# A change to a kernel

A Trainium2 kernel in Tile. Each change is traced through the code before it is run; then its result is given, and at the end why.

## The inputs

From the reference program:

~~~python
kernel_name = 'mk_xattn_ffn_d2_seqx_r8_1f17cd'
~~~

The reference program's inputs, by name, type and shape:

~~~text
x: float32 [8, 128, 512]
ctx_4096: float32 [8, 128, 512]
mask_1x1xSxS2_ff0: float32 [1, 1, 128, 128]
L0_xattn_Wq: float32 [512, 512]
L0_xattn_bq: float32 [512]
L0_xattn_Wk: float32 [512, 512]
L0_xattn_bk: float32 [512]
L0_ffn_W: float32 [512, 512]
L0_ffn_b: float32 [512]
L0_ffn_A: float32 [64, 512]
L0_ffn_B: float32 [512, 64]
L0_ffn_gate_w: float32 [4, 512]
L0_ffn_gate_b: float32 [4]
L1_xattn_q_proj_w: float32 [4096, 512]
L1_xattn_k_proj_w: float32 [1024, 512]
L1_xattn_v_proj_w: float32 [1024, 512]
L1_xattn_o_proj_w: float32 [512, 4096]
L1_xattn_q_norm_w: float32 [128]
L1_xattn_k_norm_w: float32 [128]
L1_ffn_gate_w: int32 [512, 1792]
L1_ffn_gate_z: int32 [4, 1792]
L1_ffn_gate_s: float32 [4, 1792]
L1_ffn_up_w: int32 [512, 1792]
L1_ffn_up_z: int32 [4, 1792]
L1_ffn_up_s: float32 [4, 1792]
L1_ffn_down_w: int32 [1792, 512]
L1_ffn_down_z: int32 [14, 512]
L1_ffn_down_s: float32 [14, 512]
~~~

## The kernel

This version passes the check below. Parts that the changes do not touch are left out, as marked.

~~~python
import math
from contextlib import ExitStack, nullcontext
import concourse.bass as bass
import concourse.tile as tile
from concourse import mybir
from concourse.masks import make_identity
from concourse._compat import with_exitstack
F32 = mybir.dt.float32
F32R = mybir.dt.float32r
I32 = mybir.dt.int32
AF = mybir.ActivationFunctionType
ALU = mybir.AluOpType
AX = mybir.AxisListType
PSUM = bass.MemoryType.PSUM
P = 128
D = 512
KT = D // P
NB = 8
HB = 4
TOK = HB * P
NG = 8
NREP = 4
HD = 128
SQ = 32
NQ = P // SQ
IC = 1792
NI = IC // P
LN_EPS = 1e-5
RMS_EPS = 1e-5
def f32(ap):
    return ap.bitcast(F32)
@with_exitstack
def tile_layers(ctx: ExitStack, tc: tile.TileContext, t, out: bass.AP):
    nc = tc.nc
    def pool(stack, name, bufs, space=None, side="left"):
        kw = {"side": side}
        if space is not None:
            kw["space"] = space
        return stack.enter_context(tc.tile_pool(name=name, bufs=bufs, reuse_waits="tile", **kw))
    const = pool(ctx, "const", 1)
    stage = pool(ctx, "stage", 3)
    small = pool(ctx, "small", 3)
    big = pool(ctx, "big", 2)
    dram = ctx.enter_context(tc.tile_pool(name="dram", bufs=1, space=bass.MemoryType.DRAM))
# ... lines 45 to 48 left out
    def split_pool(h, lo, src):
        nc.gpsimd.tensor_scalar(h, src, 1.0, 1.0, ALU.mult, ALU.mult)
        nc.gpsimd.tensor_tensor(lo, src, f32(h), ALU.subtract)
    def split_fast(h, lo, src):
        nc.scalar.copy(h, src)
        nc.vector.tensor_tensor(lo, src, f32(h), ALU.subtract)
    def split_both(h, lo, src):
        nc.scalar.copy(h, src)
        nc.gpsimd.tensor_tensor(lo, src, f32(h), ALU.subtract)
    def load_split(dram_ap, h, lo, split, n=D):
        s = stage.tile([P, D], F32, name="wstage")
        nc.sync.dma_start(s[:, :n], dram_ap)
        split(h, lo, s[:, :n])
    def mm3(o, ah, al, bh, bl, start, stop):
        nc.tensor.matmul(o, ah, bl, start=start, stop=False)
        nc.tensor.matmul(o, ah, bh, start=False, stop=False)
        nc.tensor.matmul(o, al, bh, start=False, stop=stop)
    def layernorm_stats(x, keep=None):
        st = small.tile([P, 6], F32, name="bnst")
        nc.vector.bn_stats(st, x)
        mv, rstd = keep or (small.tile([P, 2], F32, name="mv"), small.tile([P, 1], F32, name="rstd"))
        nc.vector.bn_aggr(mv, st)
        nc.gpsimd.tensor_scalar(rstd, mv[:, 1:2], 1.0, LN_EPS, ALU.mult, ALU.add)
        nc.gpsimd.tensor_tensor(rstd, rstd, nhalf[:, 0:1], ALU.pow)
        return mv, rstd
    def layernorm_x(x, stats=None):
        mv, rstd = stats or layernorm_stats(x)
        xn = stage.tile([P, D], F32, name="xn", bufs=2)
        nc.vector.tensor_scalar(xn, x, mv[:, 0:1], rstd, ALU.subtract, ALU.mult)
        return xn
    def layernorm_t(xn, nh, nl, cols, ps_tr, extra=None):
        tp = ps_tr.tile([P, KT, P], F32, name="tr")
        for k in range(KT):
            nc.tensor.transpose(tp[:, k, :], xn[:, k * P : (k + 1) * P], ident)
        if nh is not None:
            layernorm_cut(tp, nh, nl, cols, extra)
        return tp
    def layernorm_cut(tp, nh, nl, cols, extra=None):
        nc.scalar.copy(nh[:, :, cols], tp)
        nc.vector.tensor_tensor(nl[:, :, cols], tp, f32(nh[:, :, cols]), ALU.subtract)
        if extra is not None:
            nc.scalar.copy(extra[:, :, cols], tp)
    def layernorm_T(hf, ps_tr, extra=None, keep=None):
        nh = big.tile([P, KT, TOK], F32R, name="xnT_h")
        nl = big.tile([P, KT, TOK], F32R, name="xnT_l")
        for b in range(HB):
            st = keep and layernorm_stats(xs[hf][:, b, :], keep(b))
            layernorm_t(layernorm_x(xs[hf][:, b, :], st), nh, nl, slice(b * P, (b + 1) * P), ps_tr, extra)
        return nh, nl
    xs = [const.tile([P, HB, D], F32, name=f"xs{hf}") for hf in range(2)]
# ... lines 99 to 101 left out
    kvp = pool(skv, "kvp", 2, side="right")
    s0 = ctx.enter_context(ExitStack())
    w0 = pool(s0, "w0", 1)
    l0 = pool(s0, "l0", 1)
    cTh = [cpool.tile([P, KT, TOK], F32R, name=f"cT_h{hf}") for hf in range(2)]
    cTl = [cpool.tile([P, KT, TOK], F32R, name=f"cT_l{hf}") for hf in range(2)]
    ps_kv = pool(skv, "ps_kv", 3, PSUM, "right")
    sln = skv.enter_context(ExitStack())
    ps_tr = pool(sln, "ps_tr", 2, PSUM, "right")
    ps_s = pool(s0, "ps_s", 1, PSUM)
    ps_mm = pool(s0, "ps_mm", 2, PSUM)
    wts = {}
    def tile_w0(nm):
        wts[nm] = tuple(
            w0.tile([P, KT, D], F32R, name=("wkf0_" if nm == "WkT" else "wq0_") + p) for p in "hl"
        )
    tile_w0("WqT")
    tile_w0("WkT")
    mvk = w0.tile([P, NB, 2], F32, name="mvk")
    rsk = w0.tile([P, NB], F32, name="rsk")
    vcol = w0.tile([P, KT], F32, name="vcol")
    ucol = w0.tile([P, KT], F32, name="ucol")
    usum = w0.tile([P, 1], F32, name="usum")
    trow = w0.tile([P, NB], F32, name="trow")
    def load_w0(nm, split):
        h, lo = wts[nm]
        for k in range(KT):
# ... lines 129 to 137 stand in the diff
            ps = ps_mm.tile([P, TOK], F32, name="mm")
            cols = slice(j * P, (j + 1) * P)
            for k in range(KT):
                mm3(
                    ps, w[0][:, k, cols], w[1][:, k, cols], src[0][:, k, :], src[1][:, k, :],
# ... lines 143 to 180 stand in the diff
        nc.gpsimd.tensor_tensor(trow[:, bs], trow[:, bs], rsk[:, bs], ALU.mult)
        sp = ps_s.tile([P, HB, P], F32, name="s")
        for b in range(HB):
            cols = slice(b * P, (b + 1) * P)
            for j in range(KT):
                nc.tensor.matmul(
                    sp[:, b, :], qT[:, j, cols], kT[:, j, cols], start=(j == 0), stop=(j == KT - 1)
                )
        nm = small.tile([P, HB], F32, name="nm")
        nc.vector.tensor_reduce(nm, sp, AX.X, ALU.max, negate=True)
        nms = l0.tile([P, HB], F32, name="nms")
        nc.vector.tensor_tensor(nms, nm, trow[:, bs], ALU.subtract)
        nc.vector.tensor_tensor(nms, nms, trow[:, bs], ALU.add)
        nc.vector.tensor_scalar(nms, nms, scale0, None, ALU.mult)
        pr = l0.tile([P, HB, P], F32, name="p0")
        sm = small.tile([P, HB], F32, name="sm")
        for b in range(HB):
            nc.scalar.activation(
                pr[:, b, :], sp[:, b, :], AF.Exp, bias=nms[:, b : b + 1], scale=scale0,
                accum_out=sm[:, b : b + 1],
# ... lines 201 to 203 left out
        yield
        tp = ps_tr.tile([P, HB, P], F32, name="tr")
        for b in range(HB):
            nc.tensor.transpose(tp[:, b, :], pr[:, b, :], ident)
        pTh = l0.tile([P, HB, P], F32R, name="p0T")
        pTl = l0.tile([P, HB, P], F32, name="p0").bitcast(F32R)
        nc.scalar.copy(pTh, tp)
        nc.vector.tensor_tensor(pTl, tp, f32(pTh), ALU.subtract)
        for b in range(HB):
            ch, cl = (l0.tile([P, D], F32R, name=f"cn_{p}", bufs=1) for p in "hl")
            load_split(t["ctx"][hf * HB + b], ch, cl, split_pool)
            ps = ps_mm.tile([P, D], F32, name="mm")
            mm3(ps, pTh[:, b, :], pTl[:, b, :], ch, cl, True, True)
            nc.vector.scalar_tensor_tensor(
                xt[:, b, :], ps, rs[:, b : b + 1], xt[:, b, :], ALU.mult, ALU.add
            )
        yield
        xf = l0.tile([P, KT, TOK], F32, name="qx", bufs=2)
        nh, nl = layernorm_T(hf, ps_tr, xf)
        for b in range(HB):
            nc.gpsimd.tensor_tensor(xt[:, b, :], xt[:, b, :], b0, ALU.add)
        yield
        agp = ps_s.tile([P, HB, P], F32, name="s")
        for b in range(HB):
# ... lines 228 to 234 stand in the diff
            gs, agp[:, :, 64:68], gb.unsqueeze(1).to_broadcast([P, HB, 4]), ALU.add
        )
        gm = l0.tile([P, HB], F32, name="gm")
        nc.vector.tensor_reduce(gm, gs, AX.X, ALU.max)
        ge = l0.tile([P, HB, 4], F32, name="ge")
        nc.vector.tensor_tensor(ge, gs, gm.unsqueeze(2).to_broadcast([P, HB, 4]), ALU.subtract)
        nc.scalar.activation(ge, ge, AF.Exp)
        gsum = l0.tile([P, HB], F32, name="gsum")
        nc.vector.tensor_reduce(gsum, ge, AX.X, ALU.add)
        nc.vector.reciprocal(gsum, gsum)
        nc.vector.tensor_tensor(ge, ge, gsum.unsqueeze(2).to_broadcast([P, HB, 4]), ALU.mult)
        top = l0.tile([P, HB], F32, name="top")
        nc.vector.tensor_reduce(top, ge, AX.X, ALU.max)
        rtop = l0.tile([P, HB], F32, name="rtop")
        nc.vector.reciprocal(rtop, top)
        fac = l0.tile([P, HB, 4], F32, name="fac")
        nc.vector.tensor_tensor(fac[:, :, 0], top, rtop, ALU.mult)
        hi = l0.tile([P, HB, 4], F32, name="ghi")
        lo_ = l0.tile([P, HB, 4], F32, name="glo")
# ... lines 254 to 260 left out
        nc.vector.tensor_tensor(
            fac[:, :, 1:4], fac[:, :, 1:4], fac[:, :, 0:1].to_broadcast([P, HB, 3]), ALU.mult
        )
        hm = l0.tile([P, HB, P], F32, name="p0")
        for j, (a, z) in enumerate(((0, 8), (8, 16), (16, 32), (32, 64))):
            nc.vector.tensor_tensor(
                hm[:, :, 64 + a : 64 + z], agp[:, :, a:z], fac[:, :, j : j + 1].to_broadcast([P, HB, z - a]),
                ALU.mult,
            )
        nc.scalar.copy(hm[:, :, 0:64].bitcast(F32R), hm[:, :, 64:128])
        nc.vector.tensor_tensor(
            hm[:, :, 64:128].bitcast(F32R), hm[:, :, 64:128], hm[:, :, 0:64], ALU.subtract
        )
        yield
        tp = ps_tr.tile([P, HB, P], F32, name="tr")
        for b in range(HB):
            nc.tensor.transpose(tp[:, b, :], hm[:, b, :], ident)
        hmT = l0.tile([P, HB, P], F32R, name="p0T")
        nc.scalar.copy(hmT, tp)
        wh, wl = wts["WT"]
        for b in range(HB):
            cols = slice(b * P, (b + 1) * P)
            ps = ps_mm.tile([P, D], F32, name="mm")
            for k in range(KT):
                mm3(ps, nh[:, k, cols], nl[:, k, cols], wh[:, k, :], wl[:, k, :], k == 0, False)
# ... lines 286 to 345 stand in the diff
        r = small.tile([P, 4], F32, name="rr" + kind)
        nc.gpsimd.tensor_tensor(r[:, :n], ms[:, :n], nhalf[:, :n], ALU.pow)
# ... lines 348 to 356 stand in the diff
            kT_d[g, hf] = dram.tile([P, NQ, HB * SQ], F32, name=f"kT_d{g}_{hf}")
            v_d[g, hf] = dram.tile([2, P, HB * HD], F32, name=f"v_d{g}_{hf}")
    kvw, kvo = {}, {}
    def kv_load(g):
        wst = kvw[g] = kvp.tile([P, KT, 2 * HD], F32, name="wkv", bufs=1)
        nc.sync.dma_start(wst, t["kvT"][g].rearrange("(k p) n -> p k n", p=P))
    def kv_cut(g):
        wst = kvw[g]
# ... lines 365 to 371 stand in the diff
                kvp.tile([P, HB, HD], F32, name="kn", bufs=1),
                kvp.tile([P, HB, HD], F32R, name="vh"),
# ... lines 374 to 398 stand in the diff
        nc.sync.dma_start(v_d[g, hf][0], f32(vh).rearrange("p b d -> p (b d)"))
        nc.sync.dma_start(v_d[g, hf][1], f32(vl).rearrange("p b d -> p (b d)"))
        kb = kvp.tile([P, NQ, HB, SQ], F32, name="kT", bufs=1)
        nc.vector.transpose(
            kb.rearrange("p j b a -> p b j a"), kn.rearrange("p b (j c) -> p b j c", c=SQ)
        )
        nc.sync.dma_start(kT_d[g, hf], kb.rearrange("p j b a -> p j (b a)"))
    def kv_group(g):
        kv_load(g)
        kv_cut(g)
        for hf in range(2):
# ... lines 410 to 416 stand in the diff
    su_sb = const.tile([P, NI, KT], F32, name="su_sb")
    sd_sb = const.tile([P, KT, NI], F32, name="sd_sb")
    l1s = ctx.enter_context(ExitStack())
    pst = pool(l1s, "pst", 5)
    pk = pool(l1s, "pk", 2)
    wk = pool(l1s, "wk", 2)
    pwq = pool(l1s, "pwq", 7)
    pv = pool(l1s, "pv", 2)
    ppr = pool(l1s, "ppr", 2)
    mask_sb = wk.tile([P, NQ, P], F32, name="mask_sb", bufs=1)
    MS = ("gate", "up", "down")
    zc = wk.tile([P, len(MS), NI, D // SQ], F32, name="zc", bufs=1)
    ps_q = pool(l1s, "ps_q", 2, PSUM)
    blocks = [(g, hf) for g in range(NG - 2) for hf in range(2)]
    blocks += [(NG - 2, 0), (NG - 1, 0), (NG - 1, 1), (NG - 2, 1)]
    wsets, wset = [], []
    for j, (g, hf) in enumerate(blocks):
        if j == 0 or blocks[j - 1][0] != g:
            wsets.append((g, HB * j))
        wset.append(len(wsets) - 1)
    NU = NG * NB
    xn1 = []
    wq, wo, kTt, vht, vlt = ({} for _ in range(5))
    qps, qss, rqs, qbs, pbs, q_d, p_d, qTs, sps, nms, sms, prs, tps, pTs, avs, aTs, pos = ({} for _ in range(17))
    staged, ready = {}, {}
    def load_dma(kind, v, k):
# ... lines 443 to 446 left out
        else:
            src = t["opT"][(g * NREP + k) * HD : (g * NREP + k + 1) * HD, :]
        nc.sync.dma_start(w, src)
    def wo_tiles(v):
        return tuple(pwo.tile([P, D], F32R, name=f"wo{v % 2}_{p}") for p in "hl")
    def load_cut(kind, v, k):
        if (kind, v, k) in ready:
            h, lo = ready[kind, v, k]
        else:
            h, lo = wo_tiles(v) if kind == "o" else (pwq.tile([P, D], F32R, name=f"wq_{p}") for p in "hl")
        src = staged.pop((kind, v, k))
        nc.scalar.copy(h, src)
        (nc.gpsimd if v else nc.vector).tensor_tensor(lo, src, f32(h), ALU.subtract)
        (wq if kind == "q" else wo)[v, k] = (h, lo)
    def k_load(g, hf):
        kTt[g, hf] = pk.tile([P, NQ, HB, SQ], F32, name="kT")
# ... lines 463 to 465 left out
    def v_load(g, hf):
        for i, (d, p) in enumerate(((vht, "h"), (vlt, "l"))):
            d[g, hf] = pv.tile([P, HB, HD], F32R, name=f"v{p}")
# ... lines 469 to 471 left out
    def q_mm(u, ks):
        j, i = divmod(u, HB)
        v, cols = wset[j], slice(i * P, (i + 1) * P)
        nh, nl = xn1[blocks[j][1]]
        if ks[0] == 0:
            qps[u] = ps_q.tile([P, D], F32, name="mm")
        for k in ks:
            mm3(qps[u], nh[:, k, cols], nl[:, k, cols], *wq[v, k], k == 0, k == KT - 1)
    def q_ssq(u):
        ssq = qss[u] = small.tile([P, NREP], F32, name="qssq")
        for r in range(NREP):
            junk = wk.tile([P, HD], F32, name="junkq", bufs=1)
            nc.scalar.activation(
                junk, qps[u][:, r * HD : (r + 1) * HD], AF.Square, accum_out=ssq[:, r : r + 1]
# ... lines 486 to 488 left out
    def q_turn(u):
        q = wk.tile([P, NREP, HD], F32, name="q", bufs=1)
        nc.vector.tensor_tensor(
            q, qps.pop(u).rearrange("p (r d) -> p r d", d=HD),
            rqs.pop(u).unsqueeze(2).to_broadcast([P, NREP, HD]), ALU.mult,
        )
        qb = qbs[u] = wk.tile([P, NQ, NREP, SQ], F32, name="qb", bufs=1)
# ... lines 496 to 498 left out
    def write(src, name):
        d = dram.tile([P, NQ, NREP * SQ], F32, name=name)
# ... lines 501 to 506 left out
    def q_read(u):
        qTs[u] = wk.tile([P, NQ, NREP * SQ], F32, name="qT", bufs=6)
        read(qTs[u], q_d[u])
    def s_mm(u):
        j, i = divmod(u, HB)
        sp = sps[u] = ps_s.tile([P, NQ, P], F32, name="s")
# ... lines 513 to 516 left out
    def s_max(u):
        sp = sps[u]
        nc.vector.tensor_tensor(sp, sp, mask_sb, ALU.add)
        nms[u] = small.tile([P, NQ], F32, name="nm")
        nc.vector.tensor_reduce(nms[u], sp, AX.X, ALU.max, negate=True)
    def s_exp(u):
        pr = prs[u] = ppr.tile([P, NQ, P], F32, name="pr")
        sm = sms[u] = small.tile([P, NQ], F32, name="sm")
        for r in range(NQ):
            nc.scalar.activation(
                pr[:, r, :], sps[u][:, r, :], AF.Exp, bias=nms[u][:, r : r + 1], accum_out=sm[:, r : r + 1]
            )
    def s_norm(u):
# ... lines 530 to 532 left out
        nc.gpsimd.tensor_tensor(pr, pr, rs.unsqueeze(2).to_broadcast([P, NQ, P]), ALU.mult)
    def p_turn(u):
        pb = pbs[u] = wk.tile([P, NQ, NQ, SQ], F32, name="pb", bufs=1)
# ... lines 536 to 543 left out
    def p_cut(u):
        ph, pl = pTs[u] = tuple(pat.tile([P, NREP, P], F32R, name=f"pT_{p}") for p in "hl")
        nc.scalar.copy(ph, tps[u])
        nc.gpsimd.tensor_tensor(pl, tps[u], f32(ph), ALU.subtract)
    def av_mm(u):
        j, i = divmod(u, HB)
        av = avs[u] = ps_o.tile([P, NQ, P], F32, name="o")
        vh, vl = vht[blocks[j]][:, i, :], vlt[blocks[j]][:, i, :]
        ph, pl = pTs[u]
        nc.tensor.matmul(av, vl, ph, start=True, stop=False)
        nc.tensor.matmul(av, vh, ph, start=False, stop=False)
        nc.tensor.matmul(av, vh, pl, start=False, stop=True)
    def av_hi(u):
        aTs[u] = tuple(pat.tile([P, NREP, P], F32R, name=f"aT_{p}") for p in "hl")
# ... lines 558 to 563 left out
    def o_mm(u):
# ... lines 565 to 567 left out
        for r in range(NREP):
            wh, wl = wo[wset[j], r]
# ... lines 570 to 581 left out
        wi = staged[m, c] = wk.tile([P, NREP, P], F32, name="qT", bufs=6).bitcast(I32).rearrange("p r c -> p (r c)")
# ... lines 583 to 602 left out
    def early_unit(m, g, c):
        i = len(fill)
        p, n = {"q": (ps_q, "mm"), "s": (ps_s, "s"), "t": (ps_tr, "tr"), "o": (ps_o, "o")}[BANKS[-1 - i]]
        ps = p.tile([P, D], F32, name=n)
# ... lines 607 to 616 left out
            et[m, c, g] = wk.tile([P, NREP, P], F32, name="qT", bufs=6).rearrange("p r c -> p (r c)")
# ... lines 618 to 626 left out
        if g == KT - 1:
            nextS.append((m, c))
    def early_sum(m, c):
        nc.gpsimd.tensor_tensor(et[m, c, 0], et[m, c, 0], et[m, c, 2], ALU.add)
    def early_tanh(c):
        early[c] = fth.tile([P, TOK], F32, name="the")
        nc.scalar.activation(early[c], et["gate", c, 0], AF.Tanh, scale=0.5)
    def early_gate(c):
        nc.vector.scalar_tensor_tensor(early[c], early[c], 1.0, et["gate", c, 0], ALU.add, ALU.mult)
    def early_up(c):
        nc.vector.scalar_tensor_tensor(early[c], early[c], 0.5, et["up", c, 0], ALU.mult, ALU.mult)
    def first_o(k):
        nc.scalar.copy(wo[0, k][0], staged["o", 0, k])
    def first_rest(k):
        h, lo = wo[0, k]
        (nc.vector if k in (1, 2) else nc.gpsimd).tensor_tensor(lo, staged.pop(("o", 0, k)), f32(h), ALU.subtract)
    tasks = {}
    def at(n, kind, fn, *a):
        tasks.setdefault((n, kind), []).append((fn, a))
    cuts = {("q", 1): (-6, -5, -4, 0), ("q", 8): (45, 48, 51, 52), ("o", 6): (44, 45, 46, 47), ("o", 7): (48, 49, 50, 51)}
    order = []
    for v, (g, u0) in enumerate(wsets[1:], 1):
        for kind, n0 in (("q", u0 - 11), ("o", u0 - 7)):
            order += [(n, kind, v, k) for k, n in enumerate(cuts.get((kind, v), range(n0, n0 + KT)))]
    for n, kind, v, k in sorted(order):
# ... lines 652 to 657 left out
    for j, (g, hf) in enumerate(blocks[1:], 1):
        at(HB * j - 6, "load", k_load, g, hf)
        at(HB * j - 5, "load", v_load, g, hf)
    for i in range(3 * NI):
# ... lines 662 to 688 left out
    def fillers(count):
        for _ in range(count):
            early_unit(*fill.pop(0))
    def norm_stats(b):
        xst[b] = layernorm_stats(xs[b // HB][:, b % HB, :])
    def norm_x(b):
        xnb[b] = layernorm_x(xs[b // HB][:, b % HB, :], xst[b])
    def norm_turn(b):
        hf, i = divmod(b, HB)
        if i == 0:
            xn2[hf] = tuple(big.tile([P, KT, TOK], F32R, name=f"xnT_{p}") for p in "hl")
        xnb[b] = layernorm_t(xnb[b], None, None, None, ps_tr)
    def norm_cut(b):
        hf, i = divmod(b, HB)
        layernorm_cut(xnb[b], *xn2[hf], slice(i * P, (i + 1) * P))
# ... lines 704 to 709 left out
    ROUND = HEAD + [
        (6, q_rms), (1, p_cut),
        (3, s_mm), (7, q_mm, range(KT)), "cut", (3, s_max), (3, s_exp), (6, q_turn), (6, q_write), (3, s_norm),
        (7, q_ssq), "sub", (0, o_mm), (1, av_mm), (3, p_turn), (3, p_write), "kv", "kvout", (0, o_add),
    ]
    ENTRY = [
        (5, q_read), (2, p_read), "load", "int", "store", "kv0", (0, av_cut), (1, p_cut), (6, q_rms),
        (3, s_mm), (7, q_mm, range(KT)), "cut", (3, s_max), (3, s_exp), (6, q_turn), (6, q_write),
        "cut1", (3, s_norm), "cut2", "sub", (0, o_mm), (1, av_mm), (1, av_hi), (7, q_ssq), (3, p_turn), (3, p_write), "kv",
# ... lines 719 to 737 left out
    def round_(n):
        seq = ROUND
        if n in (-2, -1):
            seq = ENTRY
        if n >= NU - 3 * HB:
            seq = LN
        if n >= NU - 7:
            seq = LATE
            at(n, "fill0", fillers, 0 if n == NU - 7 else 3)
            at(n, "fill1", fillers, 4 if n == NU - 7 else 1)
        if n > NU - HB:
            seq = LAST
        for it in seq:
            if callable(it):
                it()
            elif isinstance(it, str):
                for fn, a in tasks.get((n, it), []):
                    fn(*a)
            elif it[1] in (norm_stats, norm_x, norm_turn, norm_cut):
                if n + it[0] in norms:
# ... lines 758 to 766 stand in the diff
        nc.sync.dma_start(zc[i * SQ : (i + 1) * SQ].bitcast(I32).rearrange("p m c b -> p (m c b)"), t["zc"])
    nc.vector.tensor_copy(zc, zc.bitcast(I32))
    xn1.extend(layernorm_T(hf, ps_tr) for hf in range(2))
    sln.close()
    ps_s = pool(l1s, "ps_s1", 2, PSUM)
    for k in range(KT):
        load_cut("q", 0, k)
    for r in range(NREP):
        nc.sync.dma_start(mask_sb[r * SQ : (r + 1) * SQ], t["mask"].rearrange("(i a) c -> a i c", a=SQ))
    for g in range(4, NG - 2):
        kv_group(g)
    k_load(*blocks[0])
    v_load(*blocks[0])
    kv_load(NG - 2)
    kv_cut(NG - 2)
    kv_load(NG - 1)
    with tc.manual_schedule():
        for n, parts in zip(range(-7, -2), ((0, 1, 2), (3,), (4,), (5,), (6,))):
            for i in parts:
                g, hf = NG - 2 + i // 4, i // 2 % 2
                at(n, "kv0" if n < -3 else "kv", kv_part, g, hf, i % 2 * 2)
                if i % 2:
                    at(n, "kv0" if n < -3 else "kvout", kv_out, g, hf)
        at(-7, "kv0", kv_cut, NG - 1)
        at(-2, "kv", kv_part, NG - 1, 1, 2)
        at(-2, "kvout", kv_out, NG - 1, 1)
        def entry_done():
            nonlocal fth, pwo, pat, ps_tr, ps_o
# ... lines 795 to 798 left out
            ps_tr = pool(l1s, "ps_tr1", 2, PSUM)
# ... lines 800 to 822 left out
        for _ in range(2):
# ... lines 824 to 832 left out
    acc = fa.tile([P, KT, 2, TOK], F32, name="acc")
# ... lines 834 to 837 left out
    def unit(eng, wf, g, rhs, s, dst, first, hs=(0, 1)):
        ps = ps_f.tile([P, 2, TOK], F32, name="f")
        w = wf[:, g * P : (g + 1) * P]
        for hf in hs:
            rh, rl = rhs(hf)
            nc.tensor.matmul(ps[:, hf, :], w, rl, start=True, stop=False)
            nc.tensor.matmul(ps[:, hf, :], w, rh, start=False, stop=True)
        sl = slice(hs[0], hs[-1] + 1)
        ps, dst = ps[:, sl, :], dst[:, sl, :]
        if first:
            nc.scalar.activation(dst, ps, AF.Copy, scale=s)
        elif eng == "P":
            nc.vector.scalar_tensor_tensor(ps, ps, s, dst, ALU.mult, ALU.add)
            return ps
        elif eng == "A":
            a2 = fa.tile([P, 2, TOK], F32, name="tmp", bufs=4)[:, sl, :]
            nc.scalar.activation(a2, ps, AF.Copy, scale=s)
            nc.gpsimd.tensor_tensor(dst, dst, a2, ALU.add)
        else:
            nc.vector.scalar_tensor_tensor(dst, ps, s, dst, ALU.mult, ALU.add)
# ... lines 858 to 860 left out
    def up_unit(m, g, c):
        s_sb = sg_sb if m == "gate" else su_sb
# ... lines 863 to 866 left out
        if g == a:
            gu[m, g] = fp.tile([P, 2, TOK], F32, name=f"{m}{g}", bufs=2)
# ... lines 869 to 874 left out
    def merge(m, c):
        a, b = (part(gu[m, g], c) for g in (0, 2))
        late(c).tensor_tensor(a, a, b, ALU.add)
    def silu(c):
        ga = part(gu["gate", 0], c)
        ths[c] = fh.tile([P, 2, TOK], F32, name="th", bufs=3)
        th = part(ths[c], c)
        nc.scalar.activation(th, ga, AF.Silu)
    def gated(c):
        th = hts[c] = ths.pop(c)
        up = upf.pop(c)
        nc.vector.tensor_tensor(part(th, c), part(th, c), part(gu["up", 0], c) if up is None else up, ALU.mult)
    def cast(c):
        th = hts[c]
        hh, hl = (fh.tile([P, 2, TOK], F32R, name=f"h_{p}") for p in "hl")
        if c < NE and c != ORDER[-1]:
            nc.scalar.copy(hh[:, 0, :], early[c])
        nc.scalar.copy(part(hh, c), part(th, c))
        hts[c] = (th, hh, hl)
    def rest(c):
        th, hh, hl = hts[c]
        if c < NE and c != ORDER[-1]:
            late(c).tensor_tensor(hl[:, 0, :], early[c], f32(hh[:, 0, :]), ALU.subtract)
        late(c).tensor_tensor(part(hl, c), part(th, c), part(f32(hh), c), ALU.subtract)
# ... lines 899 to 901 left out
    def down_unit(o, c, hs=None, eng=None):
        if o == 0 and hs != (1,):
            wfs["down", c] = weights("down", c)
        hh, hl = first_h if hs == (0,) else hts[c][1:]
        if eng is None:
            eng = "A" if o in on_act(c) else "V"
        unit(
            eng, wfs["down", c], o, lambda hf: (hh[:, hf, :], hl[:, hf, :]),
            sd_sb[:, o, c : c + 1], acc[:, o], c == ORDER[0], hs or (0, 1),
        )
    first_h = []
    def first_half():
        c = ORDER[-1]
        first_h.extend(fh.tile([P, 1, TOK], F32R, name=f"h1_{p}", bufs=1) for p in "hl")
        nc.scalar.copy(first_h[0][:, 0, :], early[c])
        nc.gpsimd.tensor_tensor(first_h[1][:, 0, :], early[c], f32(first_h[0][:, 0, :]), ALU.subtract)
    ORDER = [c for i in range(NE - 1) for c in (NE + i, i + 1)] + list(range(2 * NE - 1, NI)) + [0]
    DOWN = iter([(o, c) for c in ORDER[:-1] for o in (0, 1, 3, 2)])
    def emit(seq, i):
        c = ORDER[i] if i < NI else NI
        for it in seq.split():
            k, j = it[0], it[1:]
            if k in "gu" and c < NI:
# ... lines 925 to 928 left out
            elif k == "d":
                down_unit(*next(DOWN))
            elif k in "SHCL" and c < NI:
                {"S": silu, "H": gated, "C": cast, "L": rest}[k](c)
    for i in range(NI - 1):
        if i == NI - 6:
            first_half()
        a = f"a{i - NI + 5} " if i >= NI - 5 else ""
# ... lines 937 to 940 left out
        elif i < NI - 2:
# ... lines 942 to 945 left out
    with tc.manual_schedule(engines={ET.PE, ET.DVE, ET.Activation, ET.Pool}):
        c = ORDER[-1]
        def downs(engs):
            for e in engs:
                down_unit(*next(DOWN), eng=e)
# ... lines 951 to 955 left out
        downs("A")
# ... lines 957 to 970 left out
        def turn(hf, b, engs):
            xt = xs[hf]
            tp = ps_f.tile([P, 2, TOK], F32, name="f")
            for i in range(2):
                cols = slice((b + i) * P, (b + i + 1) * P)
                for o in range(KT):
                    nc.tensor.transpose(tp[:, i, o * P : (o + 1) * P], acc[:, o, hf, cols], ident)
            for i, e in enumerate(engs):
                x = xt[:, b + i, :]
                if e == "A":
                    a2 = fa.tile([P, 2, TOK], F32, name="tmp", bufs=4)[:, 0, :]
                    nc.scalar.copy(a2, tp[:, i, :])
                    nc.gpsimd.tensor_tensor(x, a2, x, ALU.add)
                else:
                    nc.vector.tensor_tensor(x, tp[:, i, :], x, ALU.add)
# ... lines 986 to 990 left out
        turn(1, 0, "AV")
        turn(1, 2, "VV")
def kernel(**inputs):
    import numpy as np
    import concourse.bacc as bacc
    from concourse.bass_utils import run_bass_kernel_spmd
    g = {k: np.asarray(v) for k, v in inputs.items()}
    kp = g["L1_xattn_k_proj_w"].T.reshape(D, NG, HD)
    vp = g["L1_xattn_v_proj_w"].T.reshape(D, NG, HD)
    lay = {
        "x": g["x"],
        "ctx": g["ctx_4096"],
        "ctxT": g["ctx_4096"].reshape(NB * P, D).T,
        "mask": g["mask_1x1xSxS2_ff0"].reshape(P, P),
        "WqT": g["L0_xattn_Wq"].T,
        "WkT": g["L0_xattn_Wk"].T,
        "Wq": g["L0_xattn_Wq"],
        "Wk": g["L0_xattn_Wk"],
        "bq": g["L0_xattn_bq"].reshape(1, D),
# ... lines 1010 to 1018 stand in the diff
        "opT": g["L1_xattn_o_proj_w"].T,
# ... lines 1020 to 1030 stand in the diff
    lay["zc"] = np.stack(zs).reshape(3, NI, D // SQ, SQ).transpose(3, 0, 1, 2).reshape(SQ, 3 * NI * D // SQ)
    lay = {k: np.ascontiguousarray(v) for k, v in lay.items()}
    nc = bacc.Bacc("TRN2", target_bir_lowering=False, num_devices=1)
    aps, arrays = {}, {}
    for k, a in lay.items():
        arrays[f"in_{k}"] = a
        aps[k] = nc.dram_tensor(f"in_{k}", a.shape, mybir.dt.from_np(a.dtype), kind="ExternalInput").ap()
    o = nc.dram_tensor("out_0", (NB, P, D), F32, kind="ExternalOutput").ap()
    with tile.TileContext(nc, schedule_with_timeline_sim=True) as tc:
        tile_layers(tc, aps, o)
    r = run_bass_kernel_spmd(nc, [arrays], core_ids=[0])
    return r.results[0]["out_0"]
~~~

## The check

Each version is built for the chip and then run in the instruction-level simulator with its race detector on. The run must end, and the outputs must be finite and agree with the reference within bounds. A version can fail by a data race, a semaphore race, a deadlock, NaN or inf, wrong values, a read of memory that it has not written, or a refusal by the build. The simulator fills memory that was never written with NaN and refuses most reads of bytes that still belong to an earlier tile. Tile gives a tile its slot at its first write; tiles of one tag take their slots in the order in which the code first writes them, while other ready work may be reordered; a deadlock over slots is found when the kernel is built.

## Change 1, to the kernel above

~~~diff
--- before.py
+++ after.py
@@ -129,9 +129,8 @@
             load_split(t[nm][k * P : (k + 1) * P, :], h[:, k, :], lo[:, k, :], split)
     b0 = w0.tile([P, D], F32, name="b0")
     gb = w0.tile([P, 4], F32, name="gb")
-    ag = w0.tile([P, KT, P], F32, name="ag")
+    ag = w0.tile([P, KT, 68], F32, name="ag")
     bTh, bTl = (w0.tile([P, D], F32R, name=f"bT_{p}") for p in "hl")
-    nc.vector.memset(ag[:, :, 68:128], 0.0)
     scale0 = 1.0 / math.sqrt(D)
     def proj_T(w, src, bias, dst):
         for j in range(KT):
@@ -143,38 +142,15 @@
                     k == 0, k == KT - 1,
                 )
             nc.scalar.activation(dst[:, j, :], ps, AF.Identity, bias=bias[:, j : j + 1])
-    def weight_product():
-        wq_, wk_ = wts["WqT"], wts["WkT"]
-        pss = [ps_mm.tile([P, D], F32, name="mm") for _ in range(2)]
-        pss += [ps_kv.tile([P, 2, 2 * HD], F32, name="kv").rearrange("p a b -> p (a b)") for _ in range(2)]
-        for k in range(KT):
-            for j, ps in enumerate(pss):
-                cols = slice(j * P, (j + 1) * P)
-                mm3(
-                    ps, wq_[0][:, k, cols], wq_[1][:, k, cols], wk_[0][:, k, :], wk_[1][:, k, :],
-                    k == 0, k == KT - 1,
-                )
-        mh, ml = (l0.tile([P, KT, D], F32, name="qx", bufs=2).bitcast(F32R) for _ in range(2))
-        for j, ps in enumerate(pss):
-            split_fast(mh[:, j, :], ml[:, j, :], ps)
-        wts["M"] = mh, ml
+    def dot(junk, a, b, o):
+        nc.vector.scalar_tensor_tensor(junk, a, 1.0, b, ALU.mult, ALU.mult, accum_out=o)
     def layer0(hf):
         xt = xs[hf]
-        xn = layernorm_T(
-            hf, ps_tr, keep=lambda b: (mvk[:, hf * HB + b, :], rsk[:, hf * HB + b : hf * HB + b + 1])
-        )
-        if hf == 0:
-            weight_product()
-        yield
-        kT = c_st[hf]
-        qT = w0.tile([P, KT, TOK], F32R, name="wkf0_" + "hl"[hf]).bitcast(F32)
-        proj_T(wts["M"], xn, vcol, qT)
-        yield
+        kT, qT = c_st[hf], qTs0[hf]
         bs = slice(hf * HB, (hf + 1) * HB)
         for b in range(hf * HB, (hf + 1) * HB):
             w = stage.tile([P, D], F32, name="wstage")
-            nc.gpsimd.tensor_tensor(w, xt[:, b - hf * HB, :], u_bc, ALU.mult)
-            nc.scalar.activation(w, w, AF.Identity, accum_out=trow[:, b : b + 1])
+            dot(w, xt[:, b - hf * HB, :], u_bc, trow[:, b : b + 1])
         tm = small.tile([P, HB], F32, name="tm")
         nc.gpsimd.tensor_scalar(tm, mvk[:, bs, 0], usum, None, ALU.mult)
         nc.gpsimd.tensor_tensor(trow[:, bs], trow[:, bs], tm, ALU.subtract)
@@ -228,7 +204,7 @@
             cols = slice(b * P, (b + 1) * P)
             for k in range(KT):
                 nc.tensor.matmul(
-                    agp[:, b, :], xf[:, k, cols], ag[:, k, :], start=(k == 0), stop=(k == KT - 1)
+                    agp[:, b, 0:68], xf[:, k, cols], ag[:, k, :], start=(k == 0), stop=(k == KT - 1)
                 )
         gs = l0.tile([P, HB, 4], F32, name="gs")
         nc.vector.tensor_tensor(
@@ -286,60 +262,6 @@
             nc.tensor.matmul(ps, hmT[:, b, :], bTl, start=False, stop=False)
             nc.tensor.matmul(ps, hmT[:, b, :], bTh, start=False, stop=True)
             nc.vector.tensor_tensor(xt[:, b, :], ps, xt[:, b, :], ALU.add)
-    wk_st, wq_st = (l0.tile([P, KT, D], F32, name="qx", bufs=2) for _ in range(2))
-    for k in range(KT):
-        rows = slice(k * P, (k + 1) * P)
-        nc.sync.dma_start(wq_st[:, k, :], t["Wq"][rows, :])
-        nc.sync.dma_start(wk_st[:, k, :], t["Wk"][rows, :])
-    for b in range(HB):
-        nc.sync.dma_start(xs[0][:, b, :], t["x"][b])
-    bq_bc, bk_bc = (l0.tile([P, D], F32R, name=f"cn_{p}", bufs=1).bitcast(F32) for p in "hl")
-    wkT_st, wqT_st = (l0.tile([P, KT, D], F32, name="k0T", bufs=2) for _ in range(2))
-    for b_bc, b_, w_st, w_ in ((bq_bc, "bq", wkT_st, "WkT"), (bk_bc, "bk", wqT_st, "WqT")):
-        nc.sync.dma_start(b_bc, t[b_].to_broadcast([P, D]))
-        for k in range(KT):
-            nc.sync.dma_start(w_st[:, k, :], t[w_][k * P : (k + 1) * P, :])
-    for k in range(KT):
-        for nm, st_ in (("WqT", wq_st), ("WkT", wk_st)):
-            split_fast(wts[nm][0][:, k, :], wts[nm][1][:, k, :], st_[:, k, :])
-    A, B = layer0(0), layer0(1)
-    next(A)
-    for b_bc, w_st, col in ((bq_bc, wkT_st, vcol), (bk_bc, wqT_st, ucol)):
-        for k in range(KT):
-            nc.vector.scalar_tensor_tensor(w_st[:, k, :], w_st[:, k, :], 1.0, b_bc, ALU.mult, ALU.mult, accum_out=col[:, k : k + 1])
-    u_d = dram.tile([1, D], F32, name="u_d")
-    nc.sync.dma_start(u_d.rearrange("o (k p) -> p (o k)", p=P), ucol)
-    for b in range(HB):
-        nc.sync.dma_start(xs[1][:, b, :], t["x"][HB + b])
-    u_bc = l0.tile([P, HB, P], F32R, name="p0T").bitcast(F32).rearrange("p b c -> p (b c)")
-    nc.sync.dma_start(u_bc, u_d.to_broadcast([P, D]))
-    nc.vector.tensor_reduce(usum, u_bc, AX.X, ALU.add)
-    c_st = [l0.tile([P, KT, TOK], F32, name="k0T", bufs=2) for _ in range(2)]
-    for hf in range(2):
-        for k in range(KT):
-            nc.sync.dma_start(c_st[hf][:, k, :], t["ctxT"][k * P : (k + 1) * P, hf * TOK : (hf + 1) * TOK])
-            (split_both if hf else split_fast)(cTh[hf][:, k, :], cTl[hf][:, k, :], c_st[hf][:, k, :])
-    nc.sync.dma_start(b0, t["ffn_b"].to_broadcast([P, D]))
-    nc.sync.dma_start(gb, t["gate_b"].to_broadcast([P, 4]))
-    nc.sync.dma_start(ag[:, :, 0:64], t["AT"].rearrange("(k p) r -> p k r", p=P))
-    nc.sync.dma_start(ag[:, :, 64:68], t["gwT"].rearrange("(k p) r -> p k r", p=P))
-    bs = stage.tile([P, D], F32, name="wstage")
-    nc.sync.dma_start(bs[0:64, :], t["BT"])
-    nc.sync.dma_start(bs[64:128, :], t["BT"])
-    split_pool(bTh, bTl, bs)
-    next(B)
-    next(A)
-    tile_w0("WT")
-    load_w0("WT", split_pool)
-    next(B)
-    done = False
-    order = [A, B]
-    while order:
-        for it in list(order):
-            try:
-                next(it)
-            except StopIteration:
-                order.remove(it)
     def rms_factor(ssq, n, kind):
         ms = small.tile([P, 4], F32, name="ms" + kind)
         nc.gpsimd.tensor_scalar(ms[:, :n], ssq, 1.0 / HD, RMS_EPS, ALU.mult, ALU.add)
@@ -348,9 +270,6 @@
         return r
     wqn = const.tile([P, HD], F32, name="wqn")
     wkn = const.tile([P, HD], F32, name="wkn")
-    nc.sync.dma_start(wqn, t["qnw"].to_broadcast([P, HD]))
-    nc.sync.dma_start(wkn, t["knw"].to_broadcast([P, HD]))
-    nc.vector.scalar_tensor_tensor(wkn, wkn, 1.0 / math.sqrt(HD), wqn, ALU.mult, ALU.mult)
     kT_d, v_d = {}, {}
     for g in range(NG):
         for hf in range(2):
@@ -365,7 +284,7 @@
         wh, wl = kvw[g] = tuple(kvp.tile([P, KT, 2 * HD], F32R, name=f"wkv_{p}") for p in "hl")
         for k in range(KT):
             split_fast(wh[:, k, :], wl[:, k, :], wst[:, k, :])
-    def kv_part(g, hf, b0_):
+    def kv_part(g, hf, b0_, ps=None):
         wh, wl = kvw[g]
         if b0_ == 0:
             kvo[g, hf] = (
@@ -374,25 +293,30 @@
                 kvp.tile([P, HB, HD], F32R, name="vl"),
             )
         kn, vh, vl = kvo[g, hf]
-        ps = ps_kv.tile([P, 2, 2 * HD], F32, name="kv")
-        for i in range(2):
-            cols = slice((b0_ + i) * P, (b0_ + i + 1) * P)
-            for k in range(KT):
-                mm3(
-                    ps[:, i, :], cTh[hf][:, k, cols], cTl[hf][:, k, cols], wh[:, k, :], wl[:, k, :],
-                    k == 0, k == KT - 1,
-                )
+        if ps is None:
+            ps = ps_kv.tile([P, 2, 2 * HD], F32, name="kv")
+            for i in range(2):
+                cols = slice((b0_ + i) * P, (b0_ + i + 1) * P)
+                for k in range(KT):
+                    mm3(
+                        ps[:, i, :], cTh[hf][:, k, cols], cTl[hf][:, k, cols], wh[:, k, :], wl[:, k, :],
+                        k == 0, k == KT - 1,
+                    )
+            both = [(slice(b0_, b0_ + 2), ps)]
+            ps = [ps[:, i, :] for i in range(2)]
+        else:
+            both = [(slice(b0_ + i, b0_ + i + 1), ps[i].unsqueeze(1)) for i in range(2)]
         ssq = small.tile([P, 2], F32, name="kssq")
         for i in range(2):
             junk = small.tile([P, HD], F32, name="junk", bufs=2)
-            nc.scalar.activation(junk, ps[:, i, 0:HD], AF.Square, accum_out=ssq[:, i : i + 1])
-        bs = slice(b0_, b0_ + 2)
-        nc.scalar.copy(vh[:, bs, :], ps[:, :, HD:])
-        nc.vector.tensor_tensor(vl[:, bs, :], ps[:, :, HD:], f32(vh[:, bs, :]), ALU.subtract)
+            nc.scalar.activation(junk, ps[i][:, 0:HD], AF.Square, accum_out=ssq[:, i : i + 1])
+        for bs, pp in both:
+            nc.scalar.copy(vh[:, bs, :], pp[:, :, HD:])
+            nc.vector.tensor_tensor(vl[:, bs, :], pp[:, :, HD:], f32(vh[:, bs, :]), ALU.subtract)
         rk = rms_factor(ssq, 2, "k")
         for i in range(2):
             nc.vector.scalar_tensor_tensor(
-                kn[:, b0_ + i, :], ps[:, i, 0:HD], rk[:, i : i + 1], wkn, ALU.mult, ALU.mult
+                kn[:, b0_ + i, :], ps[i][:, 0:HD], rk[:, i : i + 1], wkn, ALU.mult, ALU.mult
             )
     def kv_out(g, hf):
         kn, vh, vl = kvo.pop((g, hf))
@@ -410,7 +334,155 @@
             for b0_ in (0, 2):
                 kv_part(g, hf, b0_)
             kv_out(g, hf)
-    for g in range(4):
+    c_st = [l0.tile([P, KT, TOK], F32, name="k0T", bufs=2) for _ in range(2)]
+    wk_st, wq_st = (l0.tile([P, KT, D], F32, name="qx", bufs=2) for _ in range(2))
+    bq_bc, bk_bc = (l0.tile([P, D], F32R, name=f"cn_{p}", bufs=1).bitcast(F32) for p in "hl")
+    wkT_st = big.tile([P, KT, D], F32, name="xnT_h")
+    wqT_st = big.tile([P, KT, D], F32, name="xnT_l")
+    xnT0 = [tuple(big.tile([P, KT, TOK], F32R, name=f"xnT_{p}") for p in "hl") for _ in range(1)]
+    u_d = dram.tile([1, D], F32, name="u_d")
+    qTs0 = [None, None]
+    def load_c(hf, k):
+        nc.sync.dma_start(c_st[hf][:, k, :], t["ctxT"][k * P : (k + 1) * P, hf * TOK : (hf + 1) * TOK])
+    def stats(b):
+        layernorm_stats(xs[b // HB][:, b % HB, :], (mvk[:, b, :], rsk[:, b : b + 1]))
+    xnb0 = {}
+    def normed(b):
+        xnb0[b] = layernorm_x(xs[b // HB][:, b % HB, :], (mvk[:, b, :], rsk[:, b : b + 1]))
+    def turned(b):
+        xnb0[b] = layernorm_t(xnb0[b], None, None, None, ps_tr)
+    def cut0(b):
+        layernorm_cut(xnb0[b], *xnT0[b // HB], slice(b % HB * P, (b % HB + 1) * P))
+    def turns(b):
+        turned(b)
+        cut0(b)
+    def column(w_st, b_bc, col, k):
+        nc.gpsimd.tensor_tensor(w_st[:, k, :], w_st[:, k, :], b_bc, ALU.mult)
+        nc.scalar.activation(w_st[:, k, :], w_st[:, k, :], AF.Identity, accum_out=col[:, k : k + 1])
+    with tc.manual_schedule():
+        w0_st = kvw[0] = kvp.tile([P, KT, 2 * HD], F32, name="wkv", bufs=1)
+        for k in range(KT):
+            nc.sync.dma_start(w0_st[:, k, :], t["kvT"][0][k * P : (k + 1) * P, :])
+            load_c(0, k)
+        for k in range(KT):
+            rows = slice(k * P, (k + 1) * P)
+            nc.sync.dma_start(wq_st[:, k, :], t["Wq"][rows, :])
+            nc.sync.dma_start(wk_st[:, k, :], t["Wk"][rows, :])
+        for b in range(HB):
+            nc.sync.dma_start(xs[0][:, b, :], t["x"][b])
+        nc.sync.dma_start(wqn, t["qnw"].to_broadcast([P, HD]))
+        nc.sync.dma_start(wkn, t["knw"].to_broadcast([P, HD]))
+        nc.sync.dma_start(bq_bc, t["bq"].to_broadcast([P, D]))
+        wh, wl = kvw[0] = tuple(kvp.tile([P, KT, 2 * HD], F32R, name=f"wkv_{p}") for p in "hl")
+        banks = [ps_kv.tile([P, 2, 2 * HD], F32, name="kv")[:, 0, :] for _ in range(3)]
+        banks.append(ps_s.tile([P, HB, P], F32, name="s")[:, 0:2, :].rearrange("p a b -> p (a b)"))
+        for k in range(KT):
+            split_fast(wh[:, k, :], wl[:, k, :], w0_st[:, k, :])
+            split_fast(cTh[0][:, k, :], cTl[0][:, k, :], c_st[0][:, k, :])
+            for b, ps in enumerate(banks):
+                cols = slice(b * P, (b + 1) * P)
+                mm3(ps, cTh[0][:, k, cols], cTl[0][:, k, cols], wh[:, k, :], wl[:, k, :], k == 0, k == KT - 1)
+        kv_load(1)
+        for k in range(KT):
+            nc.sync.dma_start(wkT_st[:, k, :], t["WkT"][k * P : (k + 1) * P, :])
+        for b in range(HB):
+            nc.sync.dma_start(xs[1][:, b, :], t["x"][HB + b])
+        for k in range(KT):
+            load_c(1, k)
+        nc.sync.dma_start(bk_bc, t["bk"].to_broadcast([P, D]))
+        for k in range(KT):
+            nc.sync.dma_start(wqT_st[:, k, :], t["WqT"][k * P : (k + 1) * P, :])
+        wq_, wk_ = wts["WqT"], wts["WkT"]
+        for k in range(KT):
+            split_fast(wq_[0][:, k, :], wq_[1][:, k, :], wq_st[:, k, :])
+            (split_both if k > 1 else split_fast)(wk_[0][:, k, :], wk_[1][:, k, :], wk_st[:, k, :])
+        mh, ml = wts["M"] = tuple(l0.tile([P, KT, D], F32, name="qx", bufs=2).bitcast(F32R) for _ in range(2))
+        def product(j, ks):
+            if ks[0] == 0:
+                pm[j] = ps_mm.tile([P, D], F32, name="mm")
+            cols = slice(j * P, (j + 1) * P)
+            for k in ks:
+                mm3(pm[j], wq_[0][:, k, cols], wq_[1][:, k, cols], wk_[0][:, k, :], wk_[1][:, k, :], k == 0, k == KT - 1)
+        def product_cut(j):
+            split_fast(mh[:, j, :], ml[:, j, :], pm[j])
+        pm = {}
+        product(0, range(KT))
+        nc.vector.scalar_tensor_tensor(wkn, wkn, 1.0 / math.sqrt(HD), wqn, ALU.mult, ALU.mult)
+        for b0_ in (0, 2):
+            kv_part(0, 0, b0_, banks[b0_ : b0_ + 2])
+        stats(0)
+        stats(1)
+        product_cut(0)
+        product(1, range(KT))
+        kv_out(0, 0)
+        stats(2)
+        stats(3)
+        normed(0)
+        normed(1)
+        product_cut(1)
+        kv_cut(1)
+        product(2, range(KT))
+        turns(0)
+        turns(1)
+        normed(2)
+        normed(3)
+        for k in range(KT):
+            column(wkT_st, bq_bc, vcol, k)
+        product_cut(2)
+        product(3, (0, 1))
+        turns(2)
+        product(3, (2, 3))
+        turns(3)
+        product_cut(3)
+        for b in range(HB):
+            stats(HB + b)
+        kv_part(1, 0, 0)
+        qTs0[0], qTs0[1] = (w0.tile([P, KT, TOK], F32R, name="wkf0_" + p).bitcast(F32) for p in "hl")
+        for k in range(KT):
+            split_both(cTh[1][:, k, :], cTl[1][:, k, :], c_st[1][:, k, :])
+        normed(HB)
+        normed(HB + 1)
+        proj_T(wts["M"], xnT0[0], vcol, qTs0[0])
+        for k in range(KT):
+            column(wqT_st, bk_bc, ucol, k)
+        nc.sync.dma_start(u_d.rearrange("o (k p) -> p (o k)", p=P), ucol)
+        xnT0.append(tuple(big.tile([P, KT, TOK], F32R, name=f"xnT_{p}") for p in "hl"))
+        turns(HB)
+        normed(HB + 2)
+        turns(HB + 1)
+        normed(HB + 3)
+        u_bc = l0.tile([P, HB, P], F32R, name="p0T").bitcast(F32).rearrange("p b c -> p (b c)")
+        nc.sync.dma_start(u_bc, u_d.to_broadcast([P, D]))
+        turns(HB + 2)
+        turns(HB + 3)
+    proj_T(wts["M"], xnT0[1], vcol, qTs0[1])
+    nc.vector.tensor_reduce(usum, u_bc, AX.X, ALU.add)
+    A, B = layer0(0), layer0(1)
+    nc.sync.dma_start(b0, t["ffn_b"].to_broadcast([P, D]))
+    nc.sync.dma_start(gb, t["gate_b"].to_broadcast([P, 4]))
+    nc.sync.dma_start(ag, t["agT"].rearrange("p (k r) -> p k r", r=68))
+    bs = stage.tile([P, D], F32, name="wstage")
+    nc.sync.dma_start(bs[0:64, :], t["BT"])
+    nc.sync.dma_start(bs[64:128, :], t["BT"])
+    split_pool(bTh, bTl, bs)
+    tile_w0("WT")
+    load_w0("WT", split_pool)
+    order = [A, B]
+    while order:
+        for it in list(order):
+            try:
+                next(it)
+            except StopIteration:
+                order.remove(it)
+    kv_part(1, 0, 2)
+    kv_out(1, 0)
+    for b0_ in (0, 2):
+        kv_part(0, 1, b0_)
+    kv_out(0, 1)
+    for b0_ in (0, 2):
+        kv_part(1, 1, b0_)
+    kv_out(1, 1)
+    for g in range(2, 4):
         kv_group(g)
     s0.close()
     sg_sb = const.tile([P, NI, KT], F32, name="sg_sb")
@@ -758,9 +830,9 @@
                     it[1](norms[n + it[0]])
             elif 0 <= n + it[0] < NU:
                 it[1](n + it[0], *it[2:])
-    nc.sync.dma_start(sg_sb, t["gsT"].rearrange("(c p) g -> p c g", p=P))
-    nc.sync.dma_start(su_sb, t["usT"].rearrange("(c p) g -> p c g", p=P))
-    nc.sync.dma_start(sd_sb, t["dsT"].rearrange("(c p) g -> p c g", p=P))
+    nc.sync.dma_start(sg_sb, t["gsT"].rearrange("p (c g) -> p c g", g=KT))
+    nc.sync.dma_start(su_sb, t["usT"].rearrange("p (c g) -> p c g", g=KT))
+    nc.sync.dma_start(sd_sb, t["dsT"].rearrange("p (c g) -> p c g", g=NI))
     for k in range(KT):
         load_dma("q", 0, k)
     for i in range(NQ):
@@ -1010,9 +1082,8 @@
         "bk": g["L0_xattn_bk"].reshape(1, D),
         "WT": g["L0_ffn_W"].T,
         "ffn_b": g["L0_ffn_b"].reshape(1, D),
-        "AT": g["L0_ffn_A"].T,
+        "agT": np.concatenate([g["L0_ffn_A"], g["L0_ffn_gate_w"]]).reshape(68, KT, P).transpose(2, 1, 0).reshape(P, KT * 68),
         "BT": g["L0_ffn_B"].T,
-        "gwT": g["L0_ffn_gate_w"].T,
         "gate_b": g["L0_ffn_gate_b"].reshape(1, 4),
         "qpT": g["L1_xattn_q_proj_w"].T,
         "kvT": np.concatenate([kp, vp], axis=2).transpose(1, 0, 2),
@@ -1020,11 +1091,11 @@
         "qnw": g["L1_xattn_q_norm_w"].reshape(1, HD),
         "knw": g["L1_xattn_k_norm_w"].reshape(1, HD),
         "gate_w": g["L1_ffn_gate_w"].reshape(KT, P, NI, P).transpose(2, 1, 0, 3).reshape(NI * P, D),
-        "gsT": g["L1_ffn_gate_s"].T,
+        "gsT": g["L1_ffn_gate_s"].reshape(KT, NI, P).transpose(2, 1, 0).reshape(P, NI * KT),
         "up_w": g["L1_ffn_up_w"].reshape(KT, P, NI, P).transpose(2, 1, 0, 3).reshape(NI * P, D),
-        "usT": g["L1_ffn_up_s"].T,
+        "usT": g["L1_ffn_up_s"].reshape(KT, NI, P).transpose(2, 1, 0).reshape(P, NI * KT),
         "down_w": g["L1_ffn_down_w"],
-        "dsT": g["L1_ffn_down_s"].T,
+        "dsT": g["L1_ffn_down_s"].reshape(NI, KT, P).transpose(2, 1, 0).reshape(P, KT * NI),
     }
     zs = [g[f"L1_ffn_{m}_z"].reshape(KT, NI, P).transpose(1, 0, 2).reshape(NI, D) for m in ("gate", "up")]
     zs.append(g["L1_ffn_down_z"])
~~~

### Trace

1. Hunks, in the diff's order.
   - `ag` shrinks from `[P, KT, P]` to `[P, KT, 68]`, and its memset goes.
   - `weight_product` goes. `dot` comes. `layer0` loses its first two yields, and takes `qT` from `qTs0` and `trow` from a VectorE accumulate.
   - The gate matmul writes `agp[:, b, 0:68]`.
   - The old start sequence goes, and so do the early `wqn`/`wkn` loads.
   - `kv_part` gains `ps=None`, with one-block views.
   - The new start is a `manual_schedule` block. It touches tags `k0T`, `qx`, `cn_h/l`, `xnT_h/l`, `wkv`, `wkv_h/l`, `kn`, `vh`, `vl`, `kT`, `xn`, `p0T`, `wkf0_h/l` and PSUM tags `kv`, `s`, `mm`, `tr`.
   - After the block come `A`, `B`, the rest of the kv parts, then groups 2 and 3.
   - The scale loads and `agT` take host-side layouts.

2. Does the narrow `ag` leave read bytes unwritten? The readers of `agp` take `64:68` and, through `(0,8)…(32,64)`, columns 0 to 63. All lie below 68. The four b-groups share a 2 KiB bank, but each finishes its four k trips before the next start. The Trainium skill (PSUM) says a first matmul clears bits and not data, so finished columns stay. Closed.

3. Layout of `agT`: the concatenation is [68, 512]. `reshape(68, KT, P).transpose(2, 1, 0)` gives element (p,k,r) = row r, column k·128+p, the old "(k p) r -> p k r". `gsT`: s is [4, 1792] and becomes [P, 14, 4], which matches `sg_sb`. `dsT`: s is [14, 512] and becomes [P, 4, 14], split with `g=NI` into `sd_sb[P, KT, NI]`. `AT` and `gwT` go, together with the two loads that read them. Closed.

4. PSUM banks in the manual block: `kv` 3, `tr` 2, `s` 1, `mm` 2, eight in all. `banks` takes three `kv` tiles, `[:, 0, :]` (256 columns each), and the `s` tile, `[:, 0:2, :]` flattened to 256. The four accumulation groups interleave over k. Does a start clear a neighbour's bits? Each group has its own bank, so no. Trip k=0 starts all four; k=3 stops all four.

5. `kv_part(0, 0, b0_, banks[b0_ : b0_ + 2])`: for b0_=0, banks 0 and 1; for 2, banks 2 and 3. Bank b was computed from `cols = slice(b * P, (b + 1) * P)`, so token blocks match. `ps[i].unsqueeze(1)` is [P,1,256] and `pp[:, :, HD:]` is [P,1,128], equal to `vh[:, b0_+i : b0_+i+1, :]`. On the other path `ps` becomes two views and `both` holds the whole tile with a two-block slice, as the old code did. PSUM is read by ScalarE and VectorE only. `wkn` is loaded and multiplied before this call. Closed.

6. `wkv` has one slot. `w0_st` is first; `kv_load(1)` writes the second. Its predecessor's last readers are the four `split_fast` calls, which stand before it and depend on DMAs ahead of it on the sync queue. No cycle. `wkv_h/l` has two: group 0, group 1. The third (`kv_cut(2)`) waits for `kv_part(0, 1, 2)`, emitted earlier.

7. `kn` has one slot: (0,0), then (1,0) in `kv_part(1, 0, 0)`, after `kv_out(0, 0)` has emitted the transpose that reads the first. Then (1,0) stays open across layer 0. Does anything ask for `kn` meanwhile? Layer 0 has no kv call. After it, `kv_part(1, 0, 2)` and `kv_out(1, 0)` come before `kv_part(0, 1, 0)`. The fourth `kv` PSUM tile needs `banks[0]`, whose readers were emitted. Closed.

8. `qx`, two slots: `wq_st`, `wk_st`, then `mh`, `ml`. First writes of `mh` and `ml` are in `product_cut(0)`, after all four cuts of each source. Later `xf` wants the slot of `mh`; both `proj_T` calls precede. `wkf0_h/l`: `WkT` is last read by `product(3, (2, 3))`, and `qTs0` is written afterwards. `wq0_`: `WT` comes after all products. Closed.

9. `xnT_h`, two slots: `wkT_st` (DMA), `xnT0[0]` h at `turns(0)`, then `xnT0[1]` h at `turns(HB)`. The third can take the slot of `wkT_st`, whose columns are emitted before `turns(2)`. `xnT_l`: `wqT_st`, `xnT0[0]` l, then the third, which can take the slot of `xnT0[0]` l after its `proj_T` or that of `wqT_st` after `column(wqT_st, …)`; both stand above `xnT0.append`. Both `layernorm_T` calls inside layer 0 wait for the two `proj_T` calls, emitted earlier.

10. `xn`, two slots: normed 0,1; turns 0,1; normed 2,3; turns 2,3; normed 4,5; turns 4; normed 6; turns 5; normed 7; turns 6,7. Never are three alive. `tr` is cut right after each turn. `mm`: product j is cut before product j+2 begins; product 3 is split around `turns(2)`, whose transposes go to a `tr` bank, so its bits stand.

11. Statistics: `normed(b)` reads `mvk[:, b, :]` and `rsk`, written by `stats(b)`: 0,1 then 2,3, and 4 to 7 before `normed(HB)`. `xs[1]` is loaded before `stats(HB)`. `column` keeps the pairing WkT with bq into `vcol`, WqT with bk into `ucol`; its GpSimd product has only SBUF operands and its ScalarE sum runs over 512 columns. `vcol` is complete before `proj_T`. `ucol` goes to `u_d` and comes back in `u_bc` with the dependency through the DRAM tile.

12. Product: `mh[:, j, :]` from columns j of Wq against all of Wk, the old `weight_product`. `split_both` appears only on SBUF sources (`wk_st`, `c_st[1]`); PSUM cuts use `split_fast`. No GpSimd access to PSUM.

13. Could the shortened `layer0` change generator order? Formerly A and B were each advanced twice, then the loop ran. Now both start at the dot stage and the loop runs A, B, A, B. First writes of `p0` are A's `pr`, B's `pr`, A's `pTl`, B's `pTl`, from one slot. B's `pr` needs A's transposes, which come later in the code; this part is outside the manual block, so PE may go ahead. A's `pTl` needs B's transposes, which need a second `tr` slot, and there are two. A's `pTl` then frees for B's. `p0T`: `u_bc` is last read by B's dots and the `usum` reduction, both ahead of A's `pTh`. No cycle.

14. `dot` writes junk to `wstage` (three slots) and sums xt·u_bc into `trow`; xs is unchanged there, since its first update comes after the yield. `cn_h/l` return to `ch`, `cl` after the columns. `c_st` keeps both `k0T` slots as `kT`, and no later `k0T` tile is printed. `ag` shrinks, and the alias tiles have the old sizes, so space does not grow. The lines defining `cpool`, `skv` and `nhalf` are left out, but they stand above the new block.

15. Names: `pm` is defined before the first `product` call and filled in it; `u_bc`, `c_st` and `qTs0` exist when the generators first run.

16. Weighing: no fault was met. The riskiest new access is the first write of `xnT0[1]` in the in-order block. It is closed by the `column(wkT_st, bq_bc, vcol, k)` loop and `proj_T(wts["M"], xnT0[0], vcol, qTs0[0])` standing above it. The next is the single-slot `p0` chain, which stays open to reordering. The forecast is a pass.

Verdict before the run: it passes the check (chance of passing: 86 in 100).

### Result

The version passed the check.

## Why change 1 passed

A near version deadlocked:

~~~text
DeadlockException: Deadlock detected!
Tile kn_1318 (needed by I-1357, InstTensorScalarPtr from kernel.py::318) is waiting for a slot of tag 'kn' (without tag= or offset=, a tile's tag is its name) of pool 'kvp' (bufs=1); all of that tag's slots are held by kn_492.
Tile wkv_2133 (needed by I-2134, InstDMACopy from kernel.py::281) is waiting for a slot of tag 'wkv' (without tag= or offset=, a tile's tag is its name) of pool 'kvp' (bufs=1); all of that tag's slots are held by wkv_1709.
[cut]
~~~

From that version to this one:

~~~diff
--- before.py
+++ after.py
@@ -475,9 +475,9 @@
             except StopIteration:
                 order.remove(it)
+    kv_part(1, 0, 2)
+    kv_out(1, 0)
     for b0_ in (0, 2):
         kv_part(0, 1, b0_)
     kv_out(0, 1)
-    kv_part(1, 0, 2)
-    kv_out(1, 0)
     for b0_ in (0, 2):
         kv_part(1, 1, b0_)
~~~

The place most easily broken is the one-slot tag `kn`. `kv_part(1, 0, 0)` in the manual block first writes the `kn` of (1, 0), and only half of it. That slot is freed once `kv_out(1, 0)` has run its `nc.vector.transpose`, and that in turn needs the half written by `kv_part(1, 0, 2)`.

Here `kv_part(1, 0, 2)` and `kv_out(1, 0)` stand directly after the layer 0 loop, before `kv_part(0, 1, 0)` asks for the next `kn`. Nothing between asks for that tag.

The near version had `kv_part(0, 1, b0_)` and `kv_out(0, 1)` first. Its message says `kn_1318` waits and the slot is held by `kn_492`: the holder is likely the (1, 0) tile, the waiter the (0, 1) tile, whose first write is the `scalar_tensor_tensor` into `kn`. Tiles of one tag take slots in the code's order of first writes: the transpose of the later `kv_out(1, 0)` first writes a tile of the one-slot tag `kT` and so comes after that of `kv_out(0, 1)`, which reads the waiting `kn`; so `kv_out(1, 0)` could not free the slot. The `wkv` wait in the same message is likely the same block further on: a later `kv_load` needs the slot of `wkv_1709`, and the work queued behind the stuck `kn` does not advance. The deciding rule comes from the stated slot rule and the message.

On a chip. No chip run of this version is shown, and a pass in the simulator leaves that open.

The trace in hindsight. The forecast was right, and step 7 decided it: it follows `kn` through (0, 0), (1, 0), then (0, 1), and names `kv_part(1, 0, 2)` and `kv_out(1, 0)` as coming before. Step 16 ranks other places as riskiest, though `kn` is where the near version broke.

Step 13 rests on free reordering outside the manual block; the pass settles its doubt over `p0`. Step 14 rests on left-out lines for `cpool`, `skv` and `nhalf`.

To carry over. When a change starts a one-slot tile early and finishes it much later, check that its remaining writes and its last read stand in the code before the next first write of that tag, or that nothing, such as an in-order block, data or slot order of another tag (here `kT`), holds them behind it.
